# A change to a kernel

A Trainium2 kernel in raw Bass. Each change is traced through the code before it is run; then its result is given, and at the end why.

## The inputs

The reference program's inputs, by name, type and shape:

~~~text
x: float32 [2, 512, 128]
ctx_1024: float32 [2, 77, 128]
L0_xattn_W_q: float32 [128, 1024]
L0_xattn_W_kv: float32 [128, 2048]
L0_xattn_W_out: float32 [1024, 128]
L0_xattn_ln_gamma: float32 [128]
L0_xattn_ln_beta: float32 [128]
L0_ffn_Wg: float32 [128, 8]
L0_ffn_bg: float32 [8]
L0_ffn_W1: float32 [8, 128, 512]
L0_ffn_b1: float32 [8, 512]
L0_ffn_W3: float32 [8, 128, 512]
L0_ffn_b3: float32 [8, 512]
L0_ffn_W2: float32 [8, 512, 128]
L0_ffn_b2: float32 [8, 128]
~~~

## The kernel

This version passes the check below. Parts that the changes do not touch are left out, as marked.

~~~python
from contextlib import ExitStack
import concourse.bass as bass
from concourse import mybir
F32 = mybir.dt.float32
F32R = mybir.dt.float32r
ALU = mybir.AluOpType
ACT = mybir.ActivationFunctionType
AX = mybir.AxisListType
P = 128
# ... lines 10 to 15 stand in the diff
    INNER = w_q.shape[1]
    DH = 64
    H = INNER // DH
    PAIRS = H // 2
    E = w_1.shape[0]
    FF = w_1.shape[2]
    FC = FF // P
    T = B * S // P
    TB = S // P
    HM = H * M
    CH = -(-HM // P)
    N = B * S
    SCALE = DH ** -0.5
    assert D == P and TB * P == BANK and E == 8
    ctx = ExitStack()
    with ctx:
        def sb(name, shape, dt=F32):
            return ctx.enter_context(nc.sbuf_tensor(name, shape, dt))
        def sem(name):
            return ctx.enter_context(nc.semaphore(name))
# ... lines 36 to 54 stand in the diff
        vT = sb("vT", [P, PAIRS, B * M])
        g_hi = sb("g_hi", [P, B, HM], F32R)
        g_lo = sb("g_lo", [P, B, HM], F32R)
        voT = sb("voT", [P, B, HM])
        vo = sb("vo", [P, B, CH, P])
        stats = sb("stats", [P, T, 6])
        mv = sb("mv", [P, T, 2])
        rstd = sb("rstd", [P, T])
        xn = sb("xn", [P, T, P])
        xnT = sb("xnT", [P, T, P])
# ... lines 65 to 71 left out
        x2 = sb("x2", [P, T, P])
        xf = sb("xf", [P, T, P])
        xfT = sb("xfT", [P, N])
        xf_hi = sb("xf_hi", [P, N], F32R)
        xf_lo = sb("xf_lo", [P, N], F32R)
        lg = sb("lg", [P, TB, E])
        pr = sb("pr", [P, TB, E])
        red = sb("red", [P, TB])
        cmp_a = sb("cmp_a", [P, TB * E, E])
        cmp_b = sb("cmp_b", [P, TB * E, E])
# ... lines 82 to 87 stand in the diff
        b1_now = sb("b1_now", [P, FC])
        w_raw = sb("w_raw", [P, FC, 3, P])
        w_hi = sb("w_hi", [P, FC, 3, P], F32R)
        w_lo = sb("w_lo", [P, FC, 3, P], F32R)
        HB = 4
        old_prob = prob[:, :, :].rearrange("p n c -> p (n c)")
        silu, h, y_c = (old_prob[:, 2 * BANK * i:2 * BANK * (i + 1)].rearrange("p (n c) -> p n c", n=2) for i in range(3))
# ... lines 95 to 109 stand in the diff
        s_sub = sem("s_sub")
        s_exp = sem("s_exp")
# ... lines 112 to 114 left out
        st_mm = sem("st_mm")
        st_free = sem("st_free")
        pv_mm = sem("pv_mm")
        x2_ok = sem("x2_ok")
# ... lines 119 to 128 stand in the diff
        w_split = sem("w_split")
        b1_ok = sem("b1_ok")
        g1a = sem("g1a")
        g1b = sem("g1b")
        silu_ok = sem("silu_ok")
        gate_ok = sem("gate_ok")
        hhi_ok = sem("hhi_ok")
        hlo_ok = sem("hlo_ok")
        g2_ok = sem("g2_ok")
# ... lines 138 to 143 left out
        PER = BANK // (B * M)
        kv_groups = [range(i, min(i + PER, PAIRS)) for i in range(0, PAIRS, PER)]
        h_groups = [(par, g) for g in kv_groups for par in range(2)]
        def head_cols(a, b, par, g):
# ... lines 148 to 201 stand in the diff
                sp.wait_ge(o_ok, b + 1)
                sp.dma_start(out_v[:, b * TB:(b + 1) * TB, :], xn[:, b * TB:(b + 1) * TB, :]).then_inc(stored, 16)
            sp.wait_ge(stored, 16 * B)
        @block.gpsimd
        def _(pool):
            pool.memset(ident[:, :], 0.0).then_inc(ident_z, 1)
# ... lines 208 to 237 stand in the diff
                pool.tensor_tensor(x2[:, t, :], x_sb[:, t, :], xf[:, t, :], ALU.add).then_inc(x2_ok, 1)
            for t in range(T):
                pool.wait_ge(s_rcp, t + 1)
                pool.tensor_tensor(prob[:, t % NP_, :].rearrange("p (h m) -> p h m", h=H),
# ... lines 242 to 259 stand in the diff
                for b in range(B):
# ... lines 261 to 268 stand in the diff
                for c in range(FC // 2, FC):
                    lo_part(e, c)
# ... lines 271 to 273 left out
            for c in range(FC // 2, FC):
                lo_part(E - 1, c)
            accumulate(E - 2)
# ... lines 277 to 319 stand in the diff
            def exps(t):
                act.wait_ge(s_sub, t + 1)
                act.activation(prob[:, t % NP_, :], prob[:, t % NP_, :], ACT.Exp).then_inc(s_exp, 1)
            for i, (par, g) in enumerate(h_groups):
                act.wait_ge(st_mm, slot[("voT", i)] + 1)
                for b in range(B):
                    ins = act.activation(head_cols(voT, b, par, g), bank_heads(stage_bank(("voT", i)), b, g), ACT.Copy)
                ins.then_inc(st_free, 1)
            exps(0)
            for i, (b, g) in enumerate(vo_groups):
                act.wait_ge(st_mm, slot[("vo", i)] + 1)
                full = [c for c in g if rows(c) == P]
                src = stage_bank(("vo", i)).rearrange("p (a d) -> p a d", d=P)
                ins = act.activation(vo[:, b, full[0]:full[-1] + 1, :], src[:, 0:len(full), :], ACT.Copy)
                if len(full) < len(g):
                    c = g[-1]
# ... lines 336 to 344 stand in the diff
                        act.wait_ge(st_mm, slot[("y", t - 2)] + 1)
                    full = [c for c in g if rows(c) == P]
                    src = stage_bank(("pT", t, i)).rearrange("p (a d) -> p a d", d=P)
                    ins = act.activation(probT[:, t % 2, full[0]:full[-1] + 1, :], src[:, 0:len(full), :], ACT.Copy)
                    if len(full) < len(g):
                        c = g[-1]
# ... lines 351 to 369 stand in the diff
                    if j == 0:
# ... lines 371 to 432 stand in the diff
                dve.wait_ge(xn_split, b + 1)
                dve.tensor_tensor(xn_lo[:, half, :], xnT[:, half, :], xn_hi[:, half, :].bitcast(F32),
                                  ALU.subtract).then_inc(s_dve, 1)
# ... lines 436 to 446 left out
            for t in range(T):
                dve.wait_ge(s_mm, t + 1)
                dve.tensor_reduce(negmax[:, t, :], scores(t), AX.X, ALU.max, negate=True).then_inc(s_dve, 1)
                chain[0] += 1
                dve.wait_ge(s_dve, chain[0])
                if t >= NP_:
                    dve.wait_ge(st_mm, slot[("pT", t - NP_, len(pt_groups) - 1)] + 1)
                dve.tensor_tensor(heads(t), scores(t),
                                  negmax[:, t, :].rearrange("p (h o) -> p h o", o=1).broadcast_to([P, H, M]),
# ... lines 456 to 468 stand in the diff
                route[0] += 1
# ... lines 470 to 486 stand in the diff
                dve.wait_ge(r_dve, route[0])
                low4 = lower[:, :, :].rearrange("p e f -> p (e f)").rearrange("p (o n) -> p o n", o=1).broadcast_to([P, TB, E * E])
                b4 = cmp_b[:, :, :].rearrange("p (t e) f -> p t (e f)", t=TB)
                link(dve.tensor_tensor(b4, b4, low4, ALU.mult))
# ... lines 491 to 505 stand in the diff
                dve.wait_ge(hhi_ok, u + 1)
                dve.tensor_tensor(h_lo[:, j % HB, :], h[:, j % 2, :], h_hi[:, j % HB, :].bitcast(F32),
                                  ALU.subtract).then_inc(hlo_ok, 1)
            def combine(e, b):
                dve.wait_ge(g2_ok, 2 * FC * e + (HB + 2 * FC - 1 + b))
                dve.wait_ge(acc_ok, 2 * e + (b + 1))
# ... lines 512 to 533 stand in the diff
                dve.wait_ge(o_mm, b + 1)
                half = slice(b * TB, (b + 1) * TB)
                dve.tensor_tensor(xn[:, half, :], x2[:, half, :], psum[:, 6 + b, :].rearrange("p (t d) -> p t d", d=P),
                                  ALU.add).then_inc(o_ok, 1)
        @block.tensor
        def _(pe):
# ... lines 540 to 558 left out
            for n, (kind, i) in enumerate(plan):
# ... lines 560 to 566 stand in the diff
                bank = open_pre(n)
                if kind == "ctxT":
# ... lines 569 to 603 stand in the diff
                    pe.wait_ge(s_sub, t - 1)
                for k in range(3):
                    cols = slice(k * BANK, min((k + 1) * BANK, HM))
                    ins = mm3(psum[:, 3 * (t % 2) + k, 0:cols.stop - cols.start], xn_hi[:, t, :], xn_lo[:, t, :],
                              g_hi[:, b, cols], g_lo[:, b, cols])
                ins.then_inc(s_mm, 1)
            def open_stage(key):
# ... lines 611 to 631 stand in the diff
                    for k, c in enumerate(g):
                        ins = pe.transpose(bank[0:rows(c), k * P:(k + 1) * P], prob[:, t % NP_, c * P:c * P + rows(c)], ident[:, :])
                    ins.then_inc(st_mm, 1)
                bank = open_stage(("y", t))
                for c in range(CH):
                    if c % 4 == 0:
                        pe.wait_ge(st_free, slot[("pT", t, c // 4)] + 1)
# ... lines 639 to 674 stand in the diff
                    pe.wait_ge(y_used, 2 * e + (b + 1))
                dst = psum[:, 4 + b, :]
# ... lines 677 to 691 stand in the diff
                down(E - 1, j)
# ... lines 693 to 711 left out
    for i, (shape, dtype) in enumerate(_OUTS):
# ... lines 713 to 718 left out
~~~

## The check

Each version is built for the chip and then run in the instruction-level simulator with its race detector on. The run must end, and the outputs must be finite and agree with the reference within bounds. A version can fail by a data race, a semaphore race, a deadlock, NaN or inf, wrong values, a read of memory that it has not written, or a refusal by the build. The simulator fills memory that was never written with NaN and refuses most reads of bytes that still belong to an earlier tile. The race detector takes semaphore waits and drains, with what follows from them, as order. Queue order serves between TensorE's matmuls and transposes, except in the row-tile case below; on another engine it does not order a compute instruction's write after an earlier compute instruction's read, whatever the distance. It also counts as data races, when nothing orders them, two engines on one PSUM bank and 32-partition quadrant, reads included; two matmuls from different row tiles of one tiling mode into one bank and quadrant; and two Pool instructions in which different Q7 cores both read or both write the same 16 partitions, the cores being counted from each operand's start partition. A wait on an engine's compute instruction covers its earlier compute instructions. Most reads of SBUF or PSUM bytes last written under another tensor's name are refused, padding included.

## Change 1, to the kernel above

~~~diff
--- before.py
+++ after.py
@@ -10,6 +10,7 @@
 BANK = 512
 EPS = 1e-5
 HALF_ROOT = -0.5
+E_BASE = 2.718281828459045
 def build(nc, x, ctx_in, w_q, w_kv, w_out, gamma, beta, w_g, b_g, w_1, b_1, w_3, b_3, w_2, b_2, out):
     B, S, D = x.shape
     M = ctx_in.shape[1]
@@ -36,19 +37,21 @@
         psum = ctx.enter_context(nc.psum_tensor("psum", [P, 8, BANK], F32))
         ident = sb("ident", [P, P])
         neg_half = sb("neg_half", [P, T])
+        euler = sb("euler", [P, TB, E])
         x_sb = sb("x_sb", [P, T, P])
         ctx_sb = sb("ctx_sb", [M, B, P])
         wq_sb = sb("wq_sb", [P, INNER])
         wkv_sb = sb("wkv_sb", [P, 2 * INNER])
         wout_sb = sb("wout_sb", [P, PAIRS, P])
-        gamma_sb = sb("gamma_sb", [P, 1])
-        beta_sb = sb("beta_sb", [P, 1])
         wg_sb = sb("wg_sb", [P, E])
         bg_sb = sb("bg_sb", [P, E])
-        brow = sb("brow", [2 * E * FC, P])
-        b2row = sb("b2row", [E, P])
-        b13T = sb("b13T", [P, 2, E * FC])
-        b2T = sb("b2T", [P, E])
+        VECS = 2 * E * FC + E + 2
+        vec_rows = sb("vec_rows", [VECS, P])
+        vecs = sb("vecs", [P, VECS])
+        b13T = vecs[:, 0:2 * E * FC].rearrange("p (a n) -> p a n", a=2)
+        b2T = vecs[:, 2 * E * FC:2 * E * FC + E]
+        gamma_sb = vecs[:, VECS - 2:VECS - 1]
+        beta_sb = vecs[:, VECS - 1:VECS]
         ctxT = sb("ctxT", [P, B * M])
         wqT = sb("wqT", [P, PAIRS, P])
         kT = sb("kT", [P, PAIRS, B * M])
@@ -82,6 +85,8 @@
         lower = sb("lower", [P, E, E])
         rank = sb("rank", [P, TB, E])
         comb = sb("comb", [P, T, E])
+        logit = [lg, sb("lg1", [P, TB, E])]
+        expo = [pr, sb("pr1", [P, TB, E])]
         combT = sb("combT", [E, N])
         comb_dram = nc.dram_tensor("comb_scratch", [E, N], F32, kind="Internal")
         cb = sb("cb", [P, E, N])
@@ -95,15 +100,17 @@
         h_hi, h_lo = (g[:, :, :].rearrange("p b c -> p (b c)")[:, 0:HB * BANK].rearrange("p (n c) -> p n c", n=HB)
                       for g in (g_hi, g_lo))
         acc = sb("acc", [P, 2, BANK])
-        ld = {n: sem("ld_" + n) for n in ("x", "ctx", "wq", "wk", "wv", "wout", "affine", "router", "bias")}
+        ld = {n: sem("ld_" + n) for n in ("x0", "x1", "ctx", "wq", "wk", "wv", "wout", "router", "vecs")}
         ident_ok = sem("ident_ok")
         ident_z = sem("ident_z")
         const_ok = sem("const_ok")
         pre_mm = sem("pre_mm")
         pre_act = sem("pre_act")
         pre_dve = sem("pre_dve")
-        ln_dve = sem("ln_dve")
+        ln_stat = sem("ln_stat")
+        ln_mv = sem("ln_mv")
         ln_pool = sem("ln_pool")
+        ln_out = sem("ln_out")
         xn_split = sem("xn_split")
         s_mm = sem("s_mm")
         s_dve = sem("s_dve")
@@ -119,10 +126,12 @@
         xf_hi_ok = sem("xf_hi_ok")
         xf_lo_ok = sem("xf_lo_ok")
         r_act = sem("r_act")
+        r_exp1 = sem("r_exp1")
         r_dve = sem("r_dve")
         r_pr = sem("r_pr")
         comb_ok = sem("comb_ok")
         comb_st = sem("comb_st")
+        cb_first = sem("cb_first")
         cb_ok = sem("cb_ok")
         raw_ok = [sem(f"raw_ok{c}") for c in range(FC)]
         hi_w = sem("hi_w")
@@ -148,54 +157,61 @@
             return a[:, b, :].rearrange("p (k two m) -> p two k m", two=2, m=M)[:, par, g.start:g.stop, :]
         def bank_heads(bank, b, g):
             return bank[:, 0:len(g) * B * M].rearrange("p (h b m) -> p h b m", b=B, m=M)[:, :, b, :]
-        plan = [("ctxT", 0), ("bias", 0)] + [("wqT", i) for i in range(PAIRS // 4)]
-        plan += [("kT", i) for i in range(len(kv_groups))] + [("vT", i) for i in range(len(kv_groups))]
-        plan += [("g", i) for i in range(len(h_groups))] + [("xnT", i) for i in range(B)]
-        emptied_by = {"ctxT": "d", "bias": "d", "wqT": "a", "kT": "a", "vT": "d", "g": "ad", "xnT": "a"}
+        plan = [("ctxT", 0)] + [("kT", i) for i in range(len(kv_groups))] + [("wqT", i) for i in range(PAIRS // 4)]
+        plan += [("g", i) for i in range(len(h_groups))] + [("vT", i) for i in range(len(kv_groups))] + [("vecs", 0)]
+        emptied_by = {"ctxT": "a", "vecs": "a", "wqT": "a", "kT": "a", "vT": "a", "g": "ad"}
         PB = 8
         def empties(n, who):
             return sum(who in emptied_by[k] for k, _ in plan[:n + 1])
         place = {key: n for n, key in enumerate(plan)}
-        stage = [("voT", i) for i in range(len(h_groups))]
+        ROUTE_AT = {T - 3: "xfT", T - 2: "logits", T - 1: "combT"}
+        FIRST_ORDER = [(0, 0), (1, 0), (2, 0), (0, 1), (1, 1), (2, 1), (3, 0), (3, 1)]
+        FIRST_DONE = [1 + max(j for j, (c, _) in enumerate(FIRST_ORDER) if c == k) for k in range(FC)]
+        LAG_T = 3
+        ORDER = [(j // 2, j % 2) for j in range(2 * FC)]
+        stage = [("xnT", b) for b in range(B)] + [("voT", i) for i in range(len(h_groups))]
         vo_groups = [(b, range(i, min(i + 4, CH))) for b in range(B) for i in range(0, CH, 4)]
         stage += [("vo", i) for i in range(len(vo_groups))]
         pt_groups = [range(i, min(i + 4, CH)) for i in range(0, CH, 4)]
         for t in range(T):
             stage += [("pT", t, i) for i in range(len(pt_groups))] + [("y", t)]
-        for b in range(B):
-            stage += [("xfT", b), ("logits", b), ("combT", b)]
+            if t in ROUTE_AT:
+                stage += [(ROUTE_AT[t], 0)]
+        stage += [("xfT", 1), ("logits", 1), ("combT", 1)]
         slot = {key: n for n, key in enumerate(stage)}
         def stage_bank(key):
             return psum[:, 6 + slot[key] % 2, :]
         def rows(c):
             return min(P, HM - c * P)
-        ln_steps = {}
         RANKED = 2 + 2 * TB
         block = ctx.enter_context(nc.Block())
         @block.sync
         def _(sp):
             x_v = x.rearrange("b (t p) d -> p (b t) d", p=P)
-            sp.dma_start(ctx_sb[:, :, :], ctx_in.rearrange("b m d -> m b d")).then_inc(ld["ctx"], 16)
+            sp.dma_start(x_sb[:, 0:TB, :], x_v[:, 0:TB, :]).then_inc(ld["x0"], 16)
             sp.dma_start(wkv_sb[:, 0:INNER], w_kv[:, 0:INNER]).then_inc(ld["wk"], 16)
-            sp.dma_start(x_sb[:, :, :], x_v).then_inc(ld["x"], 16)
+            sp.dma_start(x_sb[:, TB:T, :], x_v[:, TB:T, :]).then_inc(ld["x1"], 16)
             sp.dma_start(wkv_sb[:, INNER:2 * INNER], w_kv[:, INNER:2 * INNER]).then_inc(ld["wv"], 16)
+            sp.dma_start(wout_sb[:, :, :], w_out.rearrange("(c p) d -> p c d", p=P)).then_inc(ld["wout"], 16)
             def load_expert(e):
                 for c in range(FC):
                     cols = slice(c * P, (c + 1) * P)
-                    if not isinstance(e, int):
+                    if not isinstance(e, int) or e > 0:
                         sp.wait_ge(w_split, FC * e + (c + 1 - FC))
                     sp.dma_start(w_raw[:, c, 0, :], w_1[bass.ds(e, 1), :, cols].rearrange("a k n -> (a k) n")).then_inc(raw_ok[c], 16)
                     sp.dma_start(w_raw[:, c, 1, :], w_3[bass.ds(e, 1), :, cols].rearrange("a k n -> (a k) n")).then_inc(raw_ok[c], 16)
                     sp.dma_start(w_raw[:, c, 2, :], w_2[bass.ds(e, 1), cols, :].rearrange("a k n -> (a k) n")).then_inc(raw_ok[c], 16)
             load_expert(0)
             for b in range(B):
+                if b == 1:
+                    load_expert(1)
                 half = slice(b * BANK, (b + 1) * BANK)
                 sp.wait_ge(st_free, slot[("combT", b)] + 1)
                 sp.dma_start(comb_dram[:, half], combT[:, half]).then_inc(comb_st, 16)
                 sp.wait_ge(comb_st, 16 * (b + 1))
                 for e in range(E):
-                    sp.dma_start(cb[:, e, half], comb_dram[e:e + 1, half].partition_broadcast(P)).then_inc(cb_ok, 16)
-            with sp.Fori(1, E) as e:
+                    sp.dma_start(cb[:, e, half], comb_dram[e:e + 1, half].partition_broadcast(P)).then_inc(cb_ok if e else cb_first, 16)
+            with sp.Fori(2, E) as e:
                 load_expert(e)
             out_v = out.rearrange("b (t p) d -> p (b t) d", p=P)
             for b in range(B):
@@ -208,30 +224,40 @@
             pool.wait_ge(ident_z, 1)
             pool.affine_select(out=ident[:, :], in_=ident[:, :], compare_op=ALU.not_equal, fill=1.0,
                                base=0, pattern=[[-1, P]], channel_multiplier=1).then_inc(ident_ok, 1)
+            row = 0
+            for src in (b_1.rearrange("e (c p) -> (e c) p", p=P), b_3.rearrange("e (c p) -> (e c) p", p=P), b_2[:, :],
+                        gamma.rearrange("(o p) -> o p", o=1), beta.rearrange("(o p) -> o p", o=1)):
+                pool.dma_start(vec_rows[row:row + src.shape[0], :], src).then_inc(ld["vecs"], 16)
+                row += src.shape[0]
             pool.memset(neg_half[:, :], HALF_ROOT).then_inc(const_ok, 1)
             pool.memset(lower[:, :, :], 1.0).then_inc(const_ok, 1)
             pool.wait_ge(const_ok, 2)
             pool.affine_select(out=lower[:, :, :], in_=lower[:, :, :], compare_op=ALU.is_gt, fill=0.0,
                                base=0, pattern=[[1, E], [-1, E]], channel_multiplier=0).then_inc(const_ok, 1)
+            pool.memset(euler[:, :, :], E_BASE).then_inc(const_ok, 1)
             pool.memset(acc[:, :, :], 0.0).then_inc(acc_z, 1)
-            def rstd_step(n, tiles):
-                pool.wait_ge(ln_dve, ln_steps[("stats", n)])
+            pool.dma_start(wg_sb[:, :], w_g[:, :]).then_inc(ld["router"], 16)
+            pool.dma_start(bg_sb[:, :], b_g.partition_broadcast(P)).then_inc(ld["router"], 16)
+            groups = [0]
+            def rstd_step(tiles):
+                n = groups[0]
+                groups[0] += 1
+                pool.wait_ge(ln_mv, TB * (n + 1))
                 pool.tensor_scalar(rstd[:, tiles], mv[:, tiles, 1], EPS, None, ALU.add).then_inc(ln_pool, 1)
                 pool.wait_ge(ln_pool, 2 * n + 1)
                 pool.tensor_tensor(rstd[:, tiles], rstd[:, tiles], neg_half[:, tiles], ALU.pow).then_inc(ln_pool, 1)
-            ln_steps.update({("stats", 0): 2 * T, ("stats", 1): 5 * T, ("stats", 2): 6 * T + 2 * TB,
-                             ("stats", 3): 6 * T + 2 * TB + 3 * TB})
-            rstd_step(0, slice(0, T))
-            rstd_step(1, slice(0, T))
+            first, second = slice(0, TB), slice(TB, T)
+            for tiles in (first, second, first, second):
+                rstd_step(tiles)
             def lo_part(e, c):
                 pool.wait_ge(hi_w, FC * e + (c + 1))
                 pool.tensor_tensor(w_lo[:, c, :, :], w_raw[:, c, :, :], w_hi[:, c, :, :].bitcast(F32),
                                    ALU.subtract).then_inc(w_split, 1)
             for b in range(B):
                 half = slice(b * TB, (b + 1) * TB)
-                pool.wait_ge(pre_act, empties(place[("xnT", b)], "a"))
+                pool.wait_ge(st_free, slot[("xnT", b)] + 1)
                 pool.tensor_scalar(xn_hi[:, half, :], xnT[:, half, :], 1.0, 1.0, ALU.mult, ALU.mult).then_inc(xn_split, 1)
-            for c in range(FC // 2):
+            for c in range(FC):
                 lo_part(0, c)
             def add_x(t):
                 pool.wait_ge(st_free, slot[("y", t)] + 1)
@@ -242,18 +268,20 @@
                                    prob[:, t % NP_, :].rearrange("p (h m) -> p h m", h=H),
                                    rowsum[:, t, :].rearrange("p (h o) -> p h o", o=1).broadcast_to([P, H, M]),
                                    ALU.mult).then_inc(s_norm, 1)
-                if t >= 2:
-                    add_x(t - 2)
-                if t == 6:
-                    pass
-            add_x(T - 2)
-            rstd_step(2, slice(0, TB))
-            add_x(T - 1)
-            rstd_step(3, slice(TB, T))
-            for b in range(B):
-                half = slice(b * BANK, (b + 1) * BANK)
-                pool.wait_ge(st_free, slot[("xfT", b)] + 1)
-                pool.tensor_scalar(xf_hi[:, half], xfT[:, half], 1.0, 1.0, ALU.mult, ALU.mult).then_inc(xf_hi_ok, 1)
+                if t >= LAG_T:
+                    add_x(t - LAG_T)
+            add_x(T - LAG_T)
+            rstd_step(first)
+            for t in range(T - LAG_T + 1, T):
+                add_x(t)
+                if t == T - 2:
+                    pool.wait_ge(st_free, slot[("xfT", 0)] + 1)
+                    pool.tensor_scalar(xf_hi[:, 0:BANK], xfT[:, 0:BANK], 1.0, 1.0, ALU.mult, ALU.mult).then_inc(xf_hi_ok, 1)
+            rstd_step(second)
+            pool.wait_ge(st_free, slot[("xfT", 1)] + 1)
+            pool.tensor_scalar(xf_hi[:, BANK:N], xfT[:, BANK:N], 1.0, 1.0, ALU.mult, ALU.mult).then_inc(xf_hi_ok, 1)
+            pool.wait_ge(r_pr, 2)
+            pool.tensor_tensor(expo[1][:, :, :], euler[:, :, :], expo[1][:, :, :], ALU.pow).then_inc(r_exp1, 1)
             pool.wait_ge(acc_z, 1)
             pool.sem_inc(acc_ok, 2)
             def accumulate(e):
@@ -261,8 +289,6 @@
                     pool.wait_ge(y_used, 2 * e + (b + 3))
                     pool.wait_ge(acc_ok, 2 * e + (b + 1))
                     pool.tensor_tensor(acc[:, b, :], acc[:, b, :], y_c[:, b, :], ALU.add).then_inc(acc_ok, 1)
-            for c in range(FC // 2, FC):
-                lo_part(0, c)
             for c in range(FC // 2):
                 lo_part(1, c)
             with pool.Fori(1, E - 1) as e:
@@ -277,43 +303,40 @@
             accumulate(E - 1)
         @block.scalar
         def _(act):
+            act.dma_start(ctx_sb[:, :, :], ctx_in.rearrange("b m d -> m b d")).then_inc(ld["ctx"], 16)
             act.dma_start(wq_sb[:, :], w_q[:, :]).then_inc(ld["wq"], 16)
-            act.dma_start(wout_sb[:, :, :], w_out.rearrange("(c p) d -> p c d", p=P)).then_inc(ld["wout"], 16)
-            act.dma_start(gamma_sb[:, :], gamma.rearrange("(p o) -> p o", o=1)).then_inc(ld["affine"], 16)
-            act.dma_start(beta_sb[:, :], beta.rearrange("(p o) -> p o", o=1)).then_inc(ld["affine"], 16)
-            act.dma_start(brow[0:E * FC, :], b_1.rearrange("e (c p) -> (e c) p", p=P)).then_inc(ld["bias"], 16)
-            act.dma_start(brow[E * FC:2 * E * FC, :], b_3.rearrange("e (c p) -> (e c) p", p=P)).then_inc(ld["bias"], 16)
-            act.dma_start(b2row[:, :], b_2[:, :]).then_inc(ld["bias"], 16)
-            act.dma_start(wg_sb[:, :], w_g[:, :]).then_inc(ld["router"], 16)
-            act.dma_start(bg_sb[:, :], b_g.partition_broadcast(P)).then_inc(ld["router"], 16)
             for n, (kind, i) in enumerate(plan):
-                if "a" not in emptied_by[kind]:
-                    continue
                 bank = psum[:, n % PB, :]
                 act.wait_ge(pre_mm, n + 1)
-                if kind == "wqT":
+                if kind == "ctxT":
+                    ins = act.activation(ctxT[:, :], bank[:, 0:B * M], ACT.Copy)
+                elif kind == "vecs":
+                    ins = act.activation(vecs[:, :], bank[:, 0:VECS], ACT.Copy)
+                elif kind == "wqT":
                     ins = act.activation(wqT[:, 4 * i:4 * i + 4, :], bank.rearrange("p (a d) -> p a d", d=P), ACT.Copy)
-                elif kind == "kT":
+                elif kind in ("kT", "vT"):
                     g = kv_groups[i]
-                    ins = act.activation(kT[:, g.start:g.stop, :],
+                    ins = act.activation((kT if kind == "kT" else vT)[:, g.start:g.stop, :],
                                          bank[:, 0:len(g) * B * M].rearrange("p (a m) -> p a m", a=len(g)), ACT.Copy)
-                elif kind == "g":
+                else:
                     par, g = h_groups[i]
                     for b in range(B):
                         ins = act.activation(head_cols(g_hi, b, par, g), bank_heads(bank, b, g), ACT.Copy, scale=SCALE)
-                else:
-                    if i == 0:
-                        act.wait_ge(ld["affine"], 32)
-                    ins = act.activation(xnT[:, TB * i:TB * i + TB, :], bank.rearrange("p (a d) -> p a d", d=P),
-                                         ACT.Identity, scale=gamma_sb[:, 0:1], bias=beta_sb[:, 0:1])
                 ins.then_inc(pre_act, 1)
-            def w_hi_part(e, c):
+            act.wait_ge(pre_act, len(plan))
+            for b in range(B):
+                act.wait_ge(st_mm, slot[("xnT", b)] + 1)
+                act.activation(xnT[:, TB * b:TB * b + TB, :], stage_bank(("xnT", b)).rearrange("p (a d) -> p a d", d=P),
+                               ACT.Identity, scale=gamma_sb, bias=beta_sb).then_inc(st_free, 1)
+            def logits_of(b):
+                return stage_bank(("logits", b))[:, 0:TB * E].rearrange("p (t e) -> p t e", e=E)
+            def w_hi_part(e, c, past=None):
                 act.wait_ge(raw_ok[c], 48 * e + 48)
-                if not isinstance(e, int) or e > 0:
+                if past is not None:
+                    act.wait_ge(g2_ok, HB + past)
+                elif not isinstance(e, int) or e > 0:
                     act.wait_ge(g2_ok, HB + 2 * FC * e + (2 * c + 2 - 2 * FC))
                 act.activation(w_hi[:, c, :, :], w_raw[:, c, :, :], ACT.Copy).then_inc(hi_w, 1)
-            for c in range(FC // 2):
-                w_hi_part(0, c)
             def empty_stage(key, dst, src):
                 act.wait_ge(st_mm, slot[key] + 1)
                 act.activation(dst, src, ACT.Copy).then_inc(st_free, 1)
@@ -336,9 +359,12 @@
                     ins = act.activation(vo[0:rows(c), b, c, :], src[0:rows(c), len(full), :], ACT.Copy)
                 ins.then_inc(st_free, 1)
             exps(1)
+            for c in range(FC):
+                w_hi_part(0, c)
+            exps(2)
             for t in range(T):
-                if t + 2 < T:
-                    exps(t + 2)
+                if t + LAG_T < T:
+                    exps(t + LAG_T)
                 for i, g in enumerate(pt_groups):
                     act.wait_ge(st_mm, slot[("pT", t, i)] + 1)
                     if i == 0 and t >= 2:
@@ -351,19 +377,19 @@
                         ins = act.activation(probT[0:rows(c), t % 2, c, :], src[0:rows(c), len(full), :], ACT.Copy)
                     ins.then_inc(st_free, 1)
                 empty_stage(("y", t), xf[:, t, :], stage_bank(("y", t))[:, 0:P])
-            for b in range(B):
-                half = slice(b * BANK, (b + 1) * BANK)
-                empty_stage(("xfT", b), xfT[:, half], stage_bank(("xfT", b)))
-                if b:
-                    act.wait_ge(r_dve, RANKED)
-                empty_stage(("logits", b), lg[:, :, :], stage_bank(("logits", b))[:, 0:TB * E].rearrange("p (t e) -> p t e", e=E))
-                act.wait_ge(r_pr, b + 1)
-                act.activation(pr[:, :, :], pr[:, :, :], ACT.Exp).then_inc(r_act, 1)
-                empty_stage(("combT", b), combT[:, half], stage_bank(("combT", b))[0:E, :])
-            def experts(e, last):
+                if t in ROUTE_AT:
+                    if ROUTE_AT[t] == "logits":
+                        empty_stage(("logits", 0), lg[:, :, :], logits_of(0))
+                        act.wait_ge(r_pr, 1)
+                        act.activation(pr[:, :, :], pr[:, :, :], ACT.Exp).then_inc(r_act, 1)
+                    elif ROUTE_AT[t] == "xfT":
+                        empty_stage(("xfT", 0), xfT[:, 0:BANK], stage_bank(("xfT", 0)))
+                    else:
+                        empty_stage(("combT", 0), combT[:, 0:BANK], stage_bank(("combT", 0))[0:E, :])
+            act.preload_act_table(ACT.Silu)
+            def experts(e, first, last):
                 act.activation(b1_now[:, :], b13T[:, 0, bass.ds(FC * e, FC)], ACT.Copy).then_inc(b1_ok, 1)
-                for j in range(2 * FC):
-                    c = j // 2
+                for j, (c, _) in enumerate(FIRST_ORDER if first else ORDER):
                     u = 2 * FC * e + j
                     act.wait_ge(g1a, u + 1)
                     act.wait_ge(gate_ok, u + 1)
@@ -371,62 +397,67 @@
                         act.wait_ge(b1_ok, e + 1)
                     act.activation(silu[:, j % 2, :], psum[:, j % 2, :], ACT.Silu,
                                    bias=b1_now[:, c:c + 1]).then_inc(silu_ok, 1)
-                    act.wait_ge(gate_ok, u + 3)
-                    act.wait_ge(g2_ok, u + 1)
-                    act.activation(h_hi[:, j % HB, :], h[:, j % 2, :], ACT.Copy).then_inc(hhi_ok, 1)
-                    if j in (1, 3):
-                        w_hi_part(e, FC // 2 + c)
+                    if j > 0 or not first:
+                        hi_part(u - 1, (j - 1) % HB)
+                    if first and j == 1:
+                        empty_stage(("xfT", 1), xfT[:, BANK:N], stage_bank(("xfT", 1)))
+                    elif first and j == 2:
+                        empty_stage(("logits", 1), logit[1][:, :, :], logits_of(1))
+                    elif first and j == 6:
+                        empty_stage(("combT", 1), combT[:, BANK:N], stage_bank(("combT", 1))[0:E, :])
+                    if j in (1, 3) and not first:
+                        w_hi_part(e, FC // 2 + j // 2)
                     elif j in (5, 7) and not last:
-                        w_hi_part(e + 1, c - FC // 2)
-            with act.Fori(0, E - 1) as e:
-                experts(e, False)
-            experts(E - 1, True)
+                        w_hi_part(e + 1, j // 2 - FC // 2, past=(FIRST_DONE[j // 2 - FC // 2] if first else None))
+            def hi_part(u, slot_h):
+                act.wait_ge(gate_ok, u + 3)
+                act.wait_ge(g2_ok, u + 1)
+                act.activation(h_hi[:, slot_h, :], h[:, slot_h % 2, :], ACT.Copy).then_inc(hhi_ok, 1)
+            experts(0, True, False)
+            with act.Fori(1, E - 1) as e:
+                experts(e, False, False)
+            experts(E - 1, False, True)
+            hi_part(2 * FC * E - 1, (2 * FC - 1) % HB)
         @block.vector
         def _(dve):
             def copy_bank(n, kind, i):
                 bank = psum[:, n % PB, :]
                 dve.wait_ge(pre_mm, n + 1)
-                if kind == "ctxT":
-                    ins = dve.tensor_copy(ctxT[:, :], bank[:, 0:B * M])
-                elif kind == "bias":
-                    dve.tensor_copy(b13T[:, :, :].rearrange("p a n -> p (a n)"), bank[:, 0:2 * E * FC])
-                    ins = dve.tensor_copy(b2T[:, :], bank[:, 2 * E * FC:2 * E * FC + E])
-                elif kind == "vT":
-                    g = kv_groups[i]
-                    ins = dve.tensor_copy(vT[:, g.start:g.stop, :],
-                                          bank[:, 0:len(g) * B * M].rearrange("p (a m) -> p a m", a=len(g)))
-                else:
-                    par, g = h_groups[i]
-                    dve.wait_ge(pre_act, empties(n, "a"))
-                    for b in range(B):
-                        ins = dve.scalar_tensor_tensor(
-                            out=head_cols(g_lo, b, par, g), in0=bank_heads(bank, b, g), scalar=SCALE,
-                            in1=head_cols(g_hi, b, par, g).bitcast(F32), op0=ALU.mult, op1=ALU.subtract)
+                par, g = h_groups[i]
+                dve.wait_ge(pre_act, empties(n, "a"))
+                for b in range(B):
+                    ins = dve.scalar_tensor_tensor(
+                        out=head_cols(g_lo, b, par, g), in0=bank_heads(bank, b, g), scalar=SCALE,
+                        in1=head_cols(g_hi, b, par, g).bitcast(F32), op0=ALU.mult, op1=ALU.subtract)
                 ins.then_inc(pre_dve, 1)
-            steps = [0]
-            def layer_norm(n, src, dst, tiles):
+            stat, normed = [0], [0]
+            def ln_stats(src, tiles):
                 for t in tiles:
-                    dve.bn_stats(stats[:, t, :], src[:, t, :]).then_inc(ln_dve, 1)
-                steps[0] += len(tiles)
-                dve.wait_ge(ln_dve, steps[0])
-                for t in tiles:
-                    dve.bn_aggr(mv[:, t, :], stats[:, t, :]).then_inc(ln_dve, 1)
-                steps[0] += len(tiles)
-                assert ln_steps[("stats", n)] == steps[0], (n, steps[0])
-                dve.wait_ge(ln_dve, steps[0])
+                    dve.bn_stats(stats[:, t, :], src[:, t, :]).then_inc(ln_stat, 1)
+                    stat[0] += 1
+                for k, t in enumerate(tiles):
+                    dve.wait_ge(ln_stat, stat[0] - len(tiles) + k + 1)
+                    dve.bn_aggr(mv[:, t, :], stats[:, t, :]).then_inc(ln_mv, 1)
+            def ln_apply(n, src, dst, tiles):
                 dve.wait_ge(ln_pool, 2 * n + 2)
                 for t in tiles:
                     dve.tensor_scalar(dst[:, t, :], src[:, t, :], mv[:, t, 0:1], rstd[:, t:t + 1],
-                                      ALU.subtract, ALU.mult).then_inc(ln_dve, 1)
-                steps[0] += len(tiles)
-                dve.wait_ge(ln_dve, steps[0])
-            for n in range(2):
-                copy_bank(n, *plan[n])
-            dve.wait_ge(ld["x"], 16)
-            layer_norm(0, x_sb, xn, range(T))
-            layer_norm(1, xn, xn, range(T))
-            for n, (kind, i) in enumerate(plan[2:], 2):
-                if "d" in emptied_by[kind]:
+                                      ALU.subtract, ALU.mult).then_inc(ln_out, 1)
+            first, second = range(0, TB), range(TB, T)
+            dve.wait_ge(ld["x0"], 16)
+            ln_stats(x_sb, first)
+            dve.wait_ge(ld["x1"], 16)
+            ln_stats(x_sb, second)
+            ln_apply(0, x_sb, xn, first)
+            dve.wait_ge(ln_out, TB)
+            ln_stats(xn, first)
+            ln_apply(1, x_sb, xn, second)
+            dve.wait_ge(ln_out, 2 * TB)
+            ln_stats(xn, second)
+            ln_apply(2, xn, xn, first)
+            ln_apply(3, xn, xn, second)
+            for n, (kind, i) in enumerate(plan):
+                if kind == "g":
                     copy_bank(n, kind, i)
             for b in range(B):
                 half = slice(b * TB, (b + 1) * TB)
@@ -456,13 +487,12 @@
                                   ALU.add).then_inc(s_sub, 1)
                 if t >= 1:
                     sums(t - 1)
+                if t - LAG_T - 1 >= 0:
+                    dve.wait_ge(x2_ok, t - LAG_T)
+                    ln_stats(x2, [t - LAG_T - 1])
             sums(T - 1)
-            dve.wait_ge(x2_ok, TB)
-            layer_norm(2, x2, xf, range(0, TB))
-            dve.wait_ge(x2_ok, T)
-            layer_norm(3, x2, xf, range(TB, T))
             dve.wait_ge(ld["router"], 32)
-            dve.wait_ge(const_ok, 3)
+            dve.wait_ge(const_ok, 4)
             route = [0]
             def link(ins):
                 ins.then_inc(r_dve, 1)
@@ -470,17 +500,22 @@
                 dve.wait_ge(r_dve, route[0])
             def over_e(a):
                 return a.rearrange("p (t o) -> p t o", o=1).broadcast_to([P, TB, E])
-            for b in range(B):
+            def xf_lo_part(b):
                 half = slice(b * BANK, (b + 1) * BANK)
                 dve.wait_ge(xf_hi_ok, b + 1)
                 dve.tensor_tensor(xf_lo[:, half], xfT[:, half], xf_hi[:, half].bitcast(F32), ALU.subtract).then_inc(xf_lo_ok, 1)
+            def shift_logits(b):
+                lgb = logit[b]
                 dve.wait_ge(st_free, slot[("logits", b)] + 1)
-                link(dve.tensor_tensor(lg[:, :, :], lg[:, :, :], bg_sb[:, :].rearrange("p (o e) -> p o e", o=1).broadcast_to([P, TB, E]), ALU.add))
-                link(dve.tensor_reduce(red[:, :], lg[:, :, :], AX.X, ALU.max))
-                dve.tensor_tensor(pr[:, :, :], lg[:, :, :], over_e(red[:, :]), ALU.subtract).then_inc(r_pr, 1)
+                link(dve.tensor_tensor(lgb[:, :, :], lgb[:, :, :],
+                                       bg_sb[:, :].rearrange("p (o e) -> p o e", o=1).broadcast_to([P, TB, E]), ALU.add))
+                link(dve.tensor_reduce(red[:, :], lgb[:, :, :], AX.X, ALU.max))
+                dve.tensor_tensor(expo[b][:, :, :], lgb[:, :, :], over_e(red[:, :]), ALU.subtract).then_inc(r_pr, 1)
+            def rank_logits(b):
+                lgb = logit[b]
                 for t in range(TB):
-                    other = lg[:, t, :].rearrange("p (o e) -> p o e", o=1).broadcast_to([P, E, E])
-                    me = lg[:, t, :].rearrange("p (e o) -> p e o", o=1).broadcast_to([P, E, E])
+                    other = lgb[:, t, :].rearrange("p (o e) -> p o e", o=1).broadcast_to([P, E, E])
+                    me = lgb[:, t, :].rearrange("p (e o) -> p e o", o=1).broadcast_to([P, E, E])
                     dve.tensor_tensor(cmp_a[:, t * E:(t + 1) * E, :], other, me, ALU.is_gt).then_inc(r_dve, 1)
                     dve.tensor_tensor(cmp_b[:, t * E:(t + 1) * E, :], other, me, ALU.is_equal).then_inc(r_dve, 1)
                     route[0] += 2
@@ -491,15 +526,27 @@
                 link(dve.tensor_tensor(cmp_a[:, :, :], cmp_a[:, :, :], cmp_b[:, :, :], ALU.add))
                 link(dve.tensor_reduce(rank[:, :, :].rearrange("p t e -> p (t e)"), cmp_a[:, :, :], AX.X, ALU.add))
                 link(dve.tensor_scalar(rank[:, :, :], rank[:, :, :], 2.0, None, ALU.is_lt))
-                dve.wait_ge(r_act, b + 1)
-                link(dve.tensor_reduce(red[:, :], pr[:, :, :], AX.X, ALU.add))
+            def combine_weights(b):
+                prb = expo[b]
+                dve.wait_ge(r_exp1 if b else r_act, 1)
+                link(dve.tensor_reduce(red[:, :], prb[:, :, :], AX.X, ALU.add))
                 link(dve.reciprocal(red[:, :], red[:, :]))
-                link(dve.tensor_tensor(pr[:, :, :], pr[:, :, :], over_e(red[:, :]), ALU.mult))
-                link(dve.tensor_tensor(pr[:, :, :], pr[:, :, :], rank[:, :, :], ALU.mult))
-                link(dve.tensor_reduce(red[:, :], pr[:, :, :], AX.X, ALU.add))
+                link(dve.tensor_tensor(prb[:, :, :], prb[:, :, :], over_e(red[:, :]), ALU.mult))
+                link(dve.tensor_tensor(prb[:, :, :], prb[:, :, :], rank[:, :, :], ALU.mult))
+                link(dve.tensor_reduce(red[:, :], prb[:, :, :], AX.X, ALU.add))
                 link(dve.tensor_scalar(red[:, :], red[:, :], 1e-6, None, ALU.add))
                 link(dve.reciprocal(red[:, :], red[:, :]))
-                dve.tensor_tensor(comb[:, b * TB:(b + 1) * TB, :], pr[:, :, :], over_e(red[:, :]), ALU.mult).then_inc(comb_ok, 1)
+                dve.tensor_tensor(comb[:, b * TB:(b + 1) * TB, :], prb[:, :, :], over_e(red[:, :]), ALU.mult).then_inc(comb_ok, 1)
+            ln_apply(4, x2, xf, first)
+            dve.wait_ge(x2_ok, T - LAG_T + 1)
+            ln_stats(x2, [T - LAG_T])
+            xf_lo_part(0)
+            shift_logits(0)
+            rank_logits(0)
+            combine_weights(0)
+            for t in range(T - LAG_T + 1, T):
+                dve.wait_ge(x2_ok, t + 1)
+                ln_stats(x2, [t])
             dve.sem_inc(gate_ok, 2)
             dve.sem_inc(y_used, 2)
             def lo_part(u, j):
@@ -512,22 +559,31 @@
                 dve.scalar_tensor_tensor(out=y_c[:, b, :], in0=psum[:, 4 + b, :], scalar=b2T[:, bass.ds(e, 1)],
                                          in1=cb[:, bass.ds(e, 1), b * BANK:(b + 1) * BANK].rearrange("p a n -> p (a n)"),
                                          op0=ALU.add, op1=ALU.mult).then_inc(y_used, 1)
+            def gate(e, j, c):
+                u = 2 * FC * e + j
+                dve.wait_ge(g1b, u + 1)
+                dve.wait_ge(silu_ok, u + 1)
+                dve.scalar_tensor_tensor(out=h[:, j % 2, :], in0=psum[:, 2 + j % 2, :],
+                                         scalar=b13T[:, 1, bass.ds(FC * e + c, 1)], in1=silu[:, j % 2, :],
+                                         op0=ALU.add, op1=ALU.mult).then_inc(gate_ok, 1)
             def experts(e, first):
-                for j in range(2 * FC):
-                    c = j // 2
-                    u = 2 * FC * e + j
-                    dve.wait_ge(g1b, u + 1)
-                    dve.wait_ge(silu_ok, u + 1)
-                    dve.scalar_tensor_tensor(out=h[:, j % 2, :], in0=psum[:, 2 + j % 2, :],
-                                             scalar=b13T[:, 1, bass.ds(FC * e + c, 1)], in1=silu[:, j % 2, :],
-                                             op0=ALU.add, op1=ALU.mult).then_inc(gate_ok, 1)
-                    lo_part(u, j)
-                    if j < B and not first:
-                        combine(e - 1, j)
+                between = {0: lambda: ln_apply(5, x2, xf, second), 1: lambda: xf_lo_part(1), 2: lambda: shift_logits(1),
+                           3: lambda: rank_logits(1), 5: lambda: combine_weights(1)} if first else {}
+                for j, (c, _) in enumerate(FIRST_ORDER if first else ORDER):
+                    gate(e, j, c)
+                    if j > 0 or not first:
+                        lo_part(2 * FC * e + j - 1, (j - 1) % HB)
+                    if j in between:
+                        between[j]()
+                    if 0 < j <= B and not first:
+                        combine(e - 1, j - 1)
             experts(0, True)
-            dve.wait_ge(cb_ok, 16 * E * B)
-            with dve.Fori(1, E) as e:
+            dve.wait_ge(cb_first, 16 * B)
+            experts(1, False)
+            dve.wait_ge(cb_ok, 16 * (E - 1) * B)
+            with dve.Fori(2, E) as e:
                 experts(e, False)
+            lo_part(2 * FC * E - 1, (2 * FC - 1) % HB)
             for b in range(B):
                 combine(E - 1, b)
             for b in range(B):
@@ -560,7 +616,7 @@
                 if kind == "g":
                     par, g = h_groups[i]
                     if i == 0:
-                        pe.wait_ge(pre_act, empties(place[("kT", len(kv_groups) - 1)], "a"))
+                        pe.wait_ge(pre_act, empties(place[("wqT", PAIRS // 4 - 1)], "a"))
                     if par == 0:
                         both_parities([open_pre(n), open_pre(n + 1)], g, pre_mm, wqT, kT)
                     continue
@@ -569,35 +625,26 @@
                     pe.wait_ge(ld["ctx"], 16)
                     for b in range(B):
                         ins = pe.transpose(bank[:, b * M:(b + 1) * M], ctx_sb[:, b, :], ident[0:M, 0:M])
-                elif kind == "bias":
-                    pe.wait_ge(ld["bias"], 48)
-                    pe.transpose(bank[:, 0:2 * E * FC], brow[:, :], ident[0:2 * E * FC, 0:2 * E * FC])
-                    ins = pe.transpose(bank[:, 2 * E * FC:2 * E * FC + E], b2row[:, :], ident[0:E, 0:E])
+                elif kind == "vecs":
+                    pe.wait_ge(ld["vecs"], 80)
+                    ins = pe.transpose(bank[:, 0:VECS], vec_rows[:, :], ident[0:VECS, 0:VECS])
                 elif kind == "wqT":
                     if i == 0:
                         pe.wait_ge(ld["wq"], 16)
                     for k in range(4):
                         pair = 4 * i + k
                         ins = pe.transpose(bank[:, k * P:(k + 1) * P], wq_sb[:, pair * P:(pair + 1) * P], ident[:, :])
-                elif kind in ("kT", "vT"):
+                else:
                     if i == 0:
                         pe.wait_ge(ld["wk" if kind == "kT" else "wv"], 16)
-                        pe.wait_ge(pre_dve, 1)
+                        pe.wait_ge(pre_act, 1)
                     base = 0 if kind == "kT" else INNER
                     for k, pair in enumerate(kv_groups[i]):
                         ins = pe.matmul(bank[:, k * B * M:(k + 1) * B * M], wkv_sb[:, base + pair * P:base + (pair + 1) * P],
                                         ctxT[:, :], start=True, stop=True)
-                else:
-                    if i == 0:
-                        pe.wait_ge(ln_dve, 6 * T)
-                    for k in range(TB):
-                        ins = pe.transpose(bank[:, k * P:(k + 1) * P], xn[:, TB * i + k, :], ident[:, :])
                 ins.then_inc(pre_mm, 1)
             def score_mm(t):
                 b = t // TB
-                if t == 0:
-                    pe.wait_ge(pre_act, empties(len(plan) - 1, "a"))
-                    pe.wait_ge(pre_dve, empties(len(plan) - 1, "d"))
                 if t % TB == 0:
                     pe.wait_ge(s_dve, b + 1)
                 if t >= 2:
@@ -611,21 +658,49 @@
                 if slot[key] >= 2:
                     pe.wait_ge(st_free, slot[key] - 1)
                 return stage_bank(key)
+            pe.wait_ge(pre_act, empties(len(plan) - 1, "a"))
+            pe.wait_ge(pre_dve, empties(len(plan) - 1, "d"))
+            for b in range(B):
+                bank = open_stage(("xnT", b))
+                pe.wait_ge(ln_out, 2 * T - TB + TB * b)
+                for k in range(TB):
+                    ins = pe.transpose(bank[:, k * P:(k + 1) * P], xn[:, TB * b + k, :], ident[:, :])
+                ins.then_inc(st_mm, 1)
             score_mm(0)
             pe.wait_ge(ld["wout"], 16)
             for i, (par, g) in enumerate(h_groups):
                 if par == 0:
                     both_parities([open_stage(("voT", i)), open_stage(("voT", i + 1))], g, st_mm, wout_sb, vT)
             score_mm(1)
-            pe.wait_ge(st_free, len(h_groups))
+            pe.wait_ge(st_free, slot[("voT", len(h_groups) - 1)] + 1)
             for i, (b, g) in enumerate(vo_groups):
                 bank = open_stage(("vo", i))
                 for k, c in enumerate(g):
                     ins = pe.transpose(bank[0:rows(c), k * P:(k + 1) * P], voT[:, b, c * P:c * P + rows(c)], ident[:, :])
                 ins.then_inc(st_mm, 1)
+            score_mm(2)
+            def router_mm(kind, b):
+                bank = open_stage((kind, b))
+                if kind == "xfT":
+                    pe.wait_ge(ln_out, 2 * T + TB * (b + 1))
+                elif kind == "logits":
+                    pe.wait_ge(st_free, slot[("xfT", b)] + 1)
+                else:
+                    pe.wait_ge(comb_ok, b + 1)
+                for k in range(TB):
+                    t = TB * b + k
+                    if kind == "xfT":
+                        ins = pe.transpose(bank[:, k * P:(k + 1) * P], xf[:, t, :], ident[:, :])
+                    elif kind == "logits":
+                        ins = pe.matmul(bank[:, k * E:(k + 1) * E], xfT[:, t * P:(t + 1) * P], wg_sb[:, :],
+                                        start=True, stop=True)
+                    else:
+                        ins = pe.transpose(bank[0:E, k * P:(k + 1) * P], comb[:, t, :], ident[:, :])
+                ins.then_inc(st_mm, 1)
+            pe.wait_ge(ld["router"], 32)
             for t in range(T):
-                if t + 2 < T:
-                    score_mm(t + 2)
+                if t + LAG_T < T:
+                    score_mm(t + LAG_T)
                 pe.wait_ge(s_norm, t + 1)
                 for i, g in enumerate(pt_groups):
                     bank = open_stage(("pT", t, i))
@@ -639,36 +714,20 @@
                     ins = pe.matmul(bank[:, 0:P], probT[0:rows(c), t % 2, c, :], vo[0:rows(c), t // TB, c, :],
                                     start=(c == 0), stop=(c == CH - 1))
                 ins.then_inc(st_mm, 1)
-            pe.wait_ge(ld["router"], 32)
-            for b in range(B):
-                bank = open_stage(("xfT", b))
-                pe.wait_ge(ln_dve, 6 * T + 3 * TB * (b + 1))
-                for k in range(TB):
-                    ins = pe.transpose(bank[:, k * P:(k + 1) * P], xf[:, TB * b + k, :], ident[:, :])
-                ins.then_inc(st_mm, 1)
-                bank = open_stage(("logits", b))
-                pe.wait_ge(st_free, slot[("xfT", b)] + 1)
-                for k in range(TB):
-                    ins = pe.matmul(bank[:, k * E:(k + 1) * E], xfT[:, b * BANK + k * P:b * BANK + (k + 1) * P], wg_sb[:, :],
-                                    start=True, stop=True)
-                ins.then_inc(st_mm, 1)
-                bank = open_stage(("combT", b))
-                pe.wait_ge(comb_ok, b + 1)
-                for k in range(TB):
-                    ins = pe.transpose(bank[0:E, k * P:(k + 1) * P], comb[:, TB * b + k, :], ident[:, :])
-                ins.then_inc(st_mm, 1)
+                if t in ROUTE_AT:
+                    router_mm(ROUTE_AT[t], 0)
             pe.sem_inc(g2_ok, HB)
             LAG = 3
-            def up(e, j):
-                c, b = j // 2, j % 2
+            def up(e, j, order=ORDER):
+                c, b = order[j]
                 u = 2 * FC * e + j
                 half = slice(b * BANK, (b + 1) * BANK)
                 pe.wait_ge(w_split, FC * e + (c + 1))
                 pe.wait_ge(gate_ok, u + 1)
                 mm3(psum[:, j % 2, :], w_hi[:, c, 0, :], w_lo[:, c, 0, :], xf_hi[:, half], xf_lo[:, half]).then_inc(g1a, 1)
                 mm3(psum[:, 2 + j % 2, :], w_hi[:, c, 1, :], w_lo[:, c, 1, :], xf_hi[:, half], xf_lo[:, half]).then_inc(g1b, 1)
-            def down(e, j):
-                c, b = j // 2, j % 2
+            def down(e, j, order=ORDER):
+                c, b = order[j]
                 u = 2 * FC * e + j
                 pe.wait_ge(hlo_ok, u + 1)
                 if c == 0:
@@ -677,15 +736,26 @@
                 pe.matmul(dst, w_hi[:, c, 2, :], h_hi[:, j % HB, :], start=(c == 0), stop=False)
                 pe.matmul(dst, w_lo[:, c, 2, :], h_hi[:, j % HB, :], start=False, stop=False)
                 pe.matmul(dst, w_hi[:, c, 2, :], h_lo[:, j % HB, :], start=False, stop=(c == FC - 1)).then_inc(g2_ok, 1)
-            pe.wait_ge(xf_lo_ok, B)
-            pe.wait_ge(st_free, len(stage))
-            for j in range(LAG):
-                up(0, j)
-            with pe.Fori(0, E - 1) as e:
+            def steady(e):
                 for j in range(2 * FC):
                     k = j + LAG
                     up(e + k // (2 * FC), k % (2 * FC)) if k >= 2 * FC else up(e, k)
                     down(e, j)
+            pe.wait_ge(xf_lo_ok, 1)
+            up(0, 0, FIRST_ORDER)
+            up(0, 1, FIRST_ORDER)
+            router_mm("xfT", 1)
+            up(0, 2, FIRST_ORDER)
+            router_mm("logits", 1)
+            pe.wait_ge(xf_lo_ok, 2)
+            for j in range(2 * FC):
+                k = j + LAG
+                up(1, k - 2 * FC) if k >= 2 * FC else up(0, k, FIRST_ORDER)
+                down(0, j, FIRST_ORDER)
+                if j == 5:
+                    router_mm("combT", 1)
+            with pe.Fori(1, E - 1) as e:
+                steady(e)
             for j in range(2 * FC):
                 if j + LAG < 2 * FC:
                     up(E - 1, j + LAG)
~~~

### Trace

1. The hunks in order.
- Constants and tensors: `E_BASE`, `euler`, `vec_rows`, `vecs` (replacing `brow`, `b2row`, `b13T`, `b2T`, `gamma_sb`, `beta_sb`), and second router buffers `lg1`, `pr1`.
- Semaphores: `ld` keys, `ln_dve` split into `ln_stat`, `ln_mv`, `ln_out`; `r_exp1` and `cb_first` are new.
- Plans: `plan` reordered, `emptied_by` changed, `xnT` moved to `stage` (banks 6 and 7), `ROUTE_AT`, `FIRST_ORDER`, `FIRST_DONE`, `LAG_T = 3`.
- SP queue: x in two halves, expert 1 loaded early, `cb_first` for expert 0's broadcasts.
- Pool: vector-row DMAs, `rstd_step` by halves, lag-3 `add_x`, `xf_hi` by halves, a pow for the second exp.
- ACT: pre-phase copies, `xnT` by stage, all four `w_hi_part(0, c)` early, `hi_part` one step behind.
- DVE: `ln_stats`/`ln_apply`, x2 stats inside the score loop, router functions split, `between` in expert 0.
- PE: vector transpose, `router_mm`, lag-3 scores, first expert in its own order.

2. Sizes. `assert D == P and TB * P == BANK` gives TB = 4. `acc` has two batch slots, the final add reads banks `6 + b`, and `FIRST_ORDER` names batches 0 and 1, so B = 2 and T = 8. `FIRST_ORDER` has chunks 0 to 3, so FC = 4 and VECS = 64 + 8 + 2 = 74.

3. Space and reads of `vecs`. Per partition the additions are 128 (`euler`) + 512 + 296 + 128 + 128 = 1192 bytes; the removals are 4 + 4 + 512 + 512 + 256 + 32 = 1320. The total shrinks. The five row DMAs fill 32 + 32 + 8 + 1 + 1 = 74 rows and raise `ld["vecs"]` to 80, which is the PE's wait. ACT writes `vecs[:, :]` from `bank[:, 0:VECS]`. Is it complete before gamma is read? `act.wait_ge(pre_act, len(plan))` stands before the `xnT` activations, and every kind in `emptied_by` contains "a", so the count is reachable and covers the write.

4. First LayerNorm round. `ln_stats(x_sb, first)` brings `ln_mv` to 4 and the second half brings it to 8. Pool group 0 waits for 4 and leaves `ln_pool` at 2; group 1 waits for 8 and leaves 4. `ln_apply(0, ...)` waits for 2, then `dve.wait_ge(ln_out, TB)` precedes `ln_stats(xn, first)`. Does that call overwrite `stats` or `mv` under a reader? The old `stats` readers increment `ln_mv`, which Pool waited on before `ln_pool` 2; the old `mv` readers are covered by `ln_out` 4. The `rstd` overwrite in group 2 waits `ln_mv` 12, whose increments follow the `ln_out` wait. This closes.

5. Second round. `ln_stats(xn, first)` gives `ln_mv` 12, and `ln_stats(xn, second)` gives 16. Groups 2 and 3 wait for 12 and 16 and leave `ln_pool` at 6 and 8. `ln_apply(2, ...)` and `(3, ...)` raise `ln_out` to 12 and 16. PE waits `2 * T - TB + TB * b`, which is 12 for b = 0 and 16 for b = 1. These match.

6. Does the later x2 round overwrite `mv` while `ln_apply(2)` may still read it? DVE waits `xn_split`; Pool gave that after `st_free` of `xnT`, ACT after `st_mm`, and PE after `ln_out` 12 and 16. The chain orders the reads first.

7. x2 round, in the DVE loop: `if t - LAG_T - 1 >= 0:` then `dve.wait_ge(x2_ok, t - LAG_T)` and `ln_stats(x2, [t - LAG_T - 1])`. By hand:
- t = 0..3: no call.
- t = 4: waits `x2_ok` 1, tile 0, `ln_mv` becomes 17.
- t = 5: tile 1, 18.
- t = 6: tile 2, 19.
- t = 7: waits `x2_ok` 4, tile 3, 20.
Pool's group 4 (`rstd_step(first)`) waits `TB * 5` = 20, so it can go. It leaves `ln_pool` at 10, which `ln_apply(4, x2, xf, first)` waits for. `ln_out` reaches 20, and `router_mm("xfT", 0)` waits `2 * T + TB` = 20. The first half is fine.

8. Second half. After `ln_apply(4, ...)` come `dve.wait_ge(x2_ok, T - LAG_T + 1)`, which is 6, and `ln_stats(x2, [T - LAG_T])`, which is tile 5; `ln_mv` becomes 21. After `combine_weights(0)`, `for t in range(T - LAG_T + 1, T)` handles tiles 6 and 7: `ln_mv` 22 and 23. Where is tile 4 measured? The score loop ends at tile 3 and the next call names tile 5. No printed call covers tile 4. The semaphore `ln_mv` is created by this change and the omitted lines are unchanged, so none of them can increment it. The final value is 16 + 7 = 23.

9. Who needs the twenty-fourth? Pool's group 5, `rstd_step(second)`, executes `pool.wait_ge(ln_mv, TB * (n + 1))` with n = 5, that is 24. The group number is right: two for x, two for xn, `rstd_step(first)` as 4, then this one. Pool stops there and `ln_pool` stays at 10.

10. What follows. DVE in `experts(0, True)` at j = 0 runs `gate(0, 0, 0)`, then `ln_apply(5, x2, xf, second)`, which waits `ln_pool` 12 and never passes. `ln_out` stays at 20, while PE's `router_mm("xfT", 1)` waits `2 * T + 2 * TB` = 24. ACT then waits for `st_mm` of `xfT` 1 or for later gates. All queues stop.

11. Can the kernel reach that point? DVE at t = 7 needs `score_mm(7)`, issued in PE's t = 4 trip, before the first router transpose. ACT's `exps(7)` is likewise in its t = 4 trip. Pool's `add_x(5)` needs y 5, which ACT empties before `xfT` 0. The first `xf_hi` half follows `add_x(6)`, and y 6 comes from PE's t = 6 trip before `logits` 0. `comb_ok` 1 follows `r_act` 1, which ACT gives in its t = 6 trip. If NP_, whose line is left out, were to block one of these, the result would also be a hang.

12. Remaining places. `r_exp1` is incremented after `r_pr` 2, and Pool's pow takes its base from `euler`, an SBUF operand written earlier on the same queue. `const_ok` 3 on an intermediate count is not waited for, and 4 is reachable. `FIRST_DONE` is [4, 5, 6, 8], the last down step of each chunk in the new order. `cb_first` gets 2 increments of 16 for the wait of 32. `cb_ok` gets 7 * 2 increments for `16 * (E - 1) * B`. No earlier race appears in these.

13. Weighing. The missing statistics of tile 4 leave `ln_mv` one short of a required wait on every schedule. Wrong values for tile 4 would need the kernel to get past that wait, which it does not. The forecast is a deadlock: Pool waits for `ln_mv` 24 with 23 the most that can arrive.

Verdict before the run: it deadlocks (chance of passing: 2 in 100).

### Result

The version deadlocked.

~~~text
DeadlockException: Deadlock detected!
simulate(): machine quiescent with 22 timeline(s) still parked — deadlock:
  core 0 I-1003: parked on SemWait { wait: SyncWait { sync_type: semaphore, id: 117, ant_name: Some("ln_pool"), wait_mode: sem_ge_imm, wait_value: Some(12), wait_reg: None }, receive_overhead_ns: 7 }
  core 0 I-1741: parked on SemWait { wait: SyncWait { sync_type: semaphore, id: 118, ant_name: Some("ln_out"), wait_mode: sem_ge_imm, wait_value: Some(24), wait_reg: None }, receive_overhead_ns: 29 }
  core 0 I-258: parked on SemWait { wait: SyncWait { sync_type: semaphore, id: 116, ant_name: Some("ln_mv"), wait_mode: sem_ge_imm, wait_value: Some(24), wait_reg: None }, receive_overhead_ns: 35 }
[cut]
~~~

## Trying a fix

Step 8 found it: the DVE timeline holding `ln_mv` short at 23 skips tile 4, so Pool parks on `ln_mv` 24, DVE on `ln_pool` 12, PE on `ln_out` 24. The later call can supply tile 4, since its `x2_ok` 6 covers it. The message is cut.

~~~diff
--- before.py
+++ after.py
@@ -540,5 +540,5 @@
             ln_apply(4, x2, xf, first)
             dve.wait_ge(x2_ok, T - LAG_T + 1)
-            ln_stats(x2, [T - LAG_T])
+            ln_stats(x2, [T - LAG_T - 1, T - LAG_T])
             xf_lo_part(0)
             shift_logits(0)
~~~

The call now measures tiles 4 and 5, so `ln_mv` reaches 22 there and 24 after tiles 6 and 7; `ln_pool` 12 and `ln_out` 24 follow. Group 4 still counts tiles 0 to 3 as its 20. Measuring tile 4 in the score loop at t = 7 would wait on `sums(7)`, issued later. No space changes. The first expert's interleaving has not run yet and may hide a race, though its counts and waits close by hand. Chance of passing: 87 in 100.

The patched version failed with a data race.

~~~text
RaceCondition: Single-core race (core 0)
WRITE(prob) without proper synchronization with prior op READ(prob) which is DVE instruction #145, but this WRITE is only synchronized with DVE instructions through #143.
Prior Instruction I-1014 : DVE TensorTensor wait:S[hhi_ok]>=1 out=[dt.float32r@g_lo_set:[[2464, 128], [1, 512]]] in=[dt.float32@prob_set+1024:[[4928, 128], [1, 512]], dt.float32@g_hi_set:[[2464, 128], [1, 512]]] op=AluOpType.subtract  update:S[hlo_ok]++1
[cut]
~~~

### A second try, on top of the first

The first fault is gone: DVE passes `ln_pool` 12, and a race it hid now shows. The message names the read, `lo_part(0, 0)` (#145, `h` slot 0, waits `hhi_ok` 1). The writer is cut; only `gate` writes `h`, so it is `gate(0, 2, 2)`. The change moved `lo_part(u - 2)` behind `gate(u - 1)` and `hi_part(u - 1)` behind `silu(u)`, so `silu_ok` u + 1 no longer covers that read. PE's `ln_out` 24 gives order only through #143, the last `ln_apply(5)` write. `gate` must wait `hlo_ok` u - 1. The same delay exposes `b1_now`: its next copy followed `gate_ok` of the last unit, hence of the last Silu; now `hi_part(u - 1)` covers one unit less. A wait on `silu_ok` 2 * FC * e restores that.

~~~diff
--- before.py
+++ after.py
@@ -389,4 +389,6 @@
             act.preload_act_table(ACT.Silu)
             def experts(e, first, last):
+                if not first:
+                    act.wait_ge(silu_ok, 2 * FC * e)
                 act.activation(b1_now[:, :], b13T[:, 0, bass.ds(FC * e, FC)], ACT.Copy).then_inc(b1_ok, 1)
                 for j, (c, _) in enumerate(FIRST_ORDER if first else ORDER):
@@ -562,4 +564,6 @@
             def gate(e, j, c):
                 u = 2 * FC * e + j
+                if not isinstance(e, int) or u >= 2:
+                    dve.wait_ge(hlo_ok, 2 * FC * e + (j - 1))
                 dve.wait_ge(g1b, u + 1)
                 dve.wait_ge(silu_ok, u + 1)
~~~

Before `gate(u)`, DVE has issued `lo_part` through u - 2, so `hlo_ok` u - 1 is reachable; before expert e, ACT has issued 2 * FC * e Silus. Each wait sits on the queue that raises its semaphore, so later increments are ordered after it, and no cycle forms. The other reuses of `silu`, `h_hi`, `h_lo`, the banks and `w_hi` close by hand. The remaining risk is a further race in code not yet reached. Chance of passing: 85 in 100.

The patched version passed the check.

The run confirms that the added tile and the two waits together clear the check; no run tested the `b1_now` wait alone. The line of the racing write is cut from the message, so that it is `gate(0, 2, 2)` is read from the code. No chip run was made: whether a chip would meet either reuse was not tested. This is a cure: tile 4 gets its statistics, and the two reuses get the order they need. `gate(u)` gives up its overlap with `lo_part(u - 2)`, and the `b1_now` copy its overlap with the last Silu. The first try's "its counts and waits close by hand" was false: the `h` reuse did not.

## Why change 1 failed

A wait for at least a count passes only if the code issues increments that add up to at least that count. Before the change, each `layer_norm` call took all the tiles of its group, and an assert compared its step total with `ln_steps`. The second rule is the check's: queue order on DVE or ACT does not order a write after an earlier read. A chip would hang at the first fault too (not run): the Trainium skill's page on debugging hangs lists an unsatisfiable set of semaphore waits as a cause.

The trace in hindsight. The forecast of a deadlock was right. Step 8 decided it by listing the tiles given to `ln_stats`, step 9 tied the total to the wait, and step 10 predicted which waits would stay parked. Step 11 leaned on the left-out line of `NP_`; the result settles that the run got as far as these waits.

The trace did not examine the delayed `lo_part`: the gate that DVE issues next after it overwrites the slot of `h` that it reads. The hang at j = 0 hid that race, and the second run, with tile 4 measured, reported it. Nor did the trace examine the delayed `hi_part`, behind which no printed wait orders the last Silu's read of `b1_now` before the next expert's copy. No run reported that likely race; the patched version orders it too.

To carry over. When a change splits per-tile work between a lagged loop and a tail, list every tile index that each part covers and compare the resulting semaphore total with the largest wait on it. When it delays a reader by a step, recheck which wait orders that read before the buffer's next write.
